# A change to a kernel

A Trainium2 kernel in Tile. Each change is traced through the code before it is run; then its result is given, and at the end why.

## The reference

~~~python
import numpy as np
import jax
import jax.numpy as jnp
def _softmax(x, axis=-1):
    return jax.nn.softmax(x, axis=axis)
def _gelu(x):
    return jax.nn.gelu(x, approximate=True)
def _silu(x):
    return jax.nn.silu(x)
def _sigmoid(x):
    return jax.nn.sigmoid(x)
def _layernorm(x, axis=-1, eps=1e-5):
    m = jnp.mean(x, axis=axis, keepdims=True)
    v = jnp.var(x, axis=axis, keepdims=True)
    return (x - m) / jnp.sqrt(v + eps)
def _scatter_add(tgt, idx, src, axis=0):
    return tgt.at[idx].add(src)
def _segment_sum(src, seg, n):
    return jax.ops.segment_sum(src, seg, n)
kernel_name = 'mk_conv_seq_d2_conv_nchw512_ecafca'
def setup_inputs(seed: int = 0):
    np.random.seed(seed)
    _w = jnp.asarray
    def _rec_inputs():
        import jax
        import jax.numpy as jnp
        _gk = jax.random.key(seed)
        x = 7.22e-05 + 1 * jax.random.normal(jax.random.fold_in(_gk, 1), (4, 512, 64, 64), jnp.float32)
        return x
    x = _rec_inputs()
    def _L0_conv_setup():
        import jax, jax.numpy as jnp
        import numpy as np
        B, C, H, W = (4, 512, 64, 64)
        CI = C // 4
        key = jax.random.key(seed)
        ks = jax.random.split(key, 9)
        s = 1.0 / np.sqrt(C)
        si = 1.0 / np.sqrt(CI)
        return {'x': jax.random.normal(ks[0], (B, C, H, W), dtype=jnp.float32), 'wq': jax.random.uniform(ks[1], (CI, C), jnp.float32, -s, s), 'bq': jax.random.uniform(ks[2], (CI,), jnp.float32, -s, s), 'wk': jax.random.uniform(ks[3], (CI, C), jnp.float32, -s, s), 'bk': jax.random.uniform(ks[4], (CI,), jnp.float32, -s, s), 'wv': jax.random.uniform(ks[5], (CI, C), jnp.float32, -s, s), 'bv': jax.random.uniform(ks[6], (CI,), jnp.float32, -s, s), 'wo': jax.random.uniform(ks[7], (C, CI), jnp.float32, -si, si), 'bo': jax.random.uniform(ks[8], (C,), jnp.float32, -si, si)}
    _L0_conv_all = _L0_conv_setup()
    _L0_conv_in = {k: v for k, v in _L0_conv_all.items() if k in ('wq', 'bq', 'wk', 'bk', 'wv', 'bv', 'wo', 'bo', )}
    del _L0_conv_all
    def _L1_conv_setup():
        import jax, jax.numpy as jnp
        import numpy as np
        K = 7
        PAD = 3
        GROUP_CH = 16
        def conv1x1(x, W):
            return jnp.einsum('bchw,oc->bohw', x, W)
        def affine(x, s, b):
            return x * s[None, :, None, None] + b[None, :, None, None]
        def involution(x, Wr, sr, br, Ws, bs):
            B, C, H, W = x.shape
            G = C // GROUP_CH
            w = jax.nn.relu(affine(conv1x1(x, Wr), sr, br))
            w = conv1x1(w, Ws) + bs[None, :, None, None]
            w = w.reshape(B, G, K * K, H, W)
            xp = jnp.pad(x, ((0, 0), (0, 0), (PAD, PAD), (PAD, PAD)))
            patches = jnp.stack([xp[:, :, i:i + H, j:j + W] for i in range(K) for j in range(K)], axis=2)
            patches = patches.reshape(B, G, GROUP_CH, K * K, H, W)
            out = jnp.einsum('bgkhw,bgckhw->bgchw', w, patches)
            return out.reshape(B, C, H, W)
        key = jax.random.key(seed)
        ks = jax.random.split(key, 5)
        B, Cin, H, W = (16, 512, 28, 28)
        Cmid = 128
        Cred = Cmid // 4
        G = Cmid // GROUP_CH
        f32 = jnp.float32
        inp = {'x': jax.random.normal(ks[0], (B, Cin, H, W), f32), 'W1': jax.random.normal(ks[1], (Cmid, Cin), f32) * 0.05, 's1': jnp.ones((Cmid,), f32), 'b1': jnp.zeros((Cmid,), f32), 'Wr': jax.random.normal(ks[2], (Cred, Cmid), f32) * 0.1, 'sr': jnp.ones((Cred,), f32), 'br': jnp.zeros((Cred,), f32), 'Ws': jax.random.normal(ks[3], (K * K * G, Cred), f32) * 0.1, 'bs': jnp.zeros((K * K * G,), f32), 'W3': jax.random.normal(ks[4], (Cin, Cmid), f32) * 0.05, 's3': jnp.ones((Cin,), f32), 'b3': jnp.zeros((Cin,), f32)}
        return inp
    _L1_conv_all = _L1_conv_setup()
    _L1_conv_in = {k: v for k, v in _L1_conv_all.items() if k in ('W1', 's1', 'b1', 'Wr', 'sr', 'br', 'Ws', 'bs', 'W3', 's3', 'b3', )}
    del _L1_conv_all
    return {
        "x": x,
        "L0_conv_wq": _L0_conv_in["wq"],
        "L0_conv_bq": _L0_conv_in["bq"],
        "L0_conv_wk": _L0_conv_in["wk"],
        "L0_conv_bk": _L0_conv_in["bk"],
        "L0_conv_wv": _L0_conv_in["wv"],
        "L0_conv_bv": _L0_conv_in["bv"],
        "L0_conv_wo": _L0_conv_in["wo"],
        "L0_conv_bo": _L0_conv_in["bo"],
        "L1_conv_W1": _L1_conv_in["W1"],
        "L1_conv_s1": _L1_conv_in["s1"],
        "L1_conv_b1": _L1_conv_in["b1"],
        "L1_conv_Wr": _L1_conv_in["Wr"],
        "L1_conv_sr": _L1_conv_in["sr"],
        "L1_conv_br": _L1_conv_in["br"],
        "L1_conv_Ws": _L1_conv_in["Ws"],
        "L1_conv_bs": _L1_conv_in["bs"],
        "L1_conv_W3": _L1_conv_in["W3"],
        "L1_conv_s3": _L1_conv_in["s3"],
        "L1_conv_b3": _L1_conv_in["b3"],
    }
def reference(x, L0_conv_wq, L0_conv_bq, L0_conv_wk, L0_conv_bk, L0_conv_wv, L0_conv_bv, L0_conv_wo, L0_conv_bo, L1_conv_W1, L1_conv_s1, L1_conv_b1, L1_conv_Wr, L1_conv_sr, L1_conv_br, L1_conv_Ws, L1_conv_bs, L1_conv_W3, L1_conv_s3, L1_conv_b3):
    import jax
    import jax.numpy as jnp
    def _L0_conv_ref(x, wq, bq, wk, bk, wv, bv, wo, bo):
        import jax, jax.numpy as jnp
        import numpy as np
        B, C, H, W = (4, 512, 64, 64)
        CI = C // 4
        b, c, h, w = x.shape
        n = h * w
        xf = x.reshape(b, c, n)
        q = jnp.einsum('oc,bcn->bon', wq, xf) + bq[:, None]
        k = jnp.einsum('oc,bcn->bon', wk, xf) + bk[:, None]
        v = jnp.einsum('oc,bcn->bon', wv, xf) + bv[:, None]
        energy = jnp.einsum('bci,bcj->bij', q, k)
        attn = jax.nn.softmax(energy, axis=-1)
        out = jnp.einsum('bcj,bij->bci', v, attn)
        out = jnp.einsum('oc,bcn->bon', wo, out) + bo[:, None]
        out = out.reshape(b, c, h, w) + x
        return out
    def _L1_conv_ref(x, W1, s1, b1, Wr, sr, br, Ws, bs, W3, s3, b3):
        import jax, jax.numpy as jnp
        import numpy as np
        K = 7
        PAD = 3
        GROUP_CH = 16
        def conv1x1(x, W):
            return jnp.einsum('bchw,oc->bohw', x, W)
        def affine(x, s, b):
            return x * s[None, :, None, None] + b[None, :, None, None]
        def involution(x, Wr, sr, br, Ws, bs):
            B, C, H, W = x.shape
            G = C // GROUP_CH
            w = jax.nn.relu(affine(conv1x1(x, Wr), sr, br))
            w = conv1x1(w, Ws) + bs[None, :, None, None]
            w = w.reshape(B, G, K * K, H, W)
            xp = jnp.pad(x, ((0, 0), (0, 0), (PAD, PAD), (PAD, PAD)))
            patches = jnp.stack([xp[:, :, i:i + H, j:j + W] for i in range(K) for j in range(K)], axis=2)
            patches = patches.reshape(B, G, GROUP_CH, K * K, H, W)
            out = jnp.einsum('bgkhw,bgckhw->bgchw', w, patches)
            return out.reshape(B, C, H, W)
        out = jax.nn.relu(affine(conv1x1(x, W1), s1, b1))
        out = involution(out, Wr, sr, br, Ws, bs)
        out = affine(conv1x1(out, W3), s3, b3)
        return out + x
    def _gn(v, G=32, eps=1e-5):
        B_, C_, H_, W_ = v.shape
        g = v.reshape(B_, G, C_ // G, H_, W_)
        m = jnp.mean(g, axis=(2, 3, 4), keepdims=True)
        s = jnp.var(g, axis=(2, 3, 4), keepdims=True)
        return ((g - m) / jnp.sqrt(s + eps)).reshape(v.shape)
    def _ln_c(v, eps=1e-6):
        m = jnp.mean(v, axis=1, keepdims=True)
        s = jnp.var(v, axis=1, keepdims=True)
        return (v - m) / jnp.sqrt(s + eps)
    def _ln_t(v, eps=1e-5):
        m = jnp.mean(v, axis=-1, keepdims=True)
        s = jnp.var(v, axis=-1, keepdims=True)
        return (v - m) / jnp.sqrt(s + eps)
    def _to_tokens(v):
        B_, C_, H_, W_ = v.shape
        return v.reshape(B_, C_, H_ * W_).transpose(0, 2, 1)
    def _from_tokens(t, like):
        B_, C_, H_, W_ = like.shape
        return t.transpose(0, 2, 1).reshape(B_, C_, H_, W_)
    x = _L0_conv_ref(x, L0_conv_wq, L0_conv_bq, L0_conv_wk, L0_conv_bk, L0_conv_wv, L0_conv_bv, L0_conv_wo, L0_conv_bo)
    x = _L1_conv_ref(x, L1_conv_W1, L1_conv_s1, L1_conv_b1, L1_conv_Wr, L1_conv_sr, L1_conv_br, L1_conv_Ws, L1_conv_bs, L1_conv_W3, L1_conv_s3, L1_conv_b3)
    return x
~~~

## The kernel

This version passes the check below.

~~~python
from contextlib import ExitStack
import concourse.bass as bass
import concourse.tile as tile
from concourse import mybir
from concourse._compat import with_exitstack
from concourse.masks import make_identity
F32 = mybir.dt.float32
AF = mybir.ActivationFunctionType
ALU = mybir.AluOpType
AX = mybir.AxisListType
B, C, H, W = 4, 512, 64, 64
N = H * W
P = 128
CT = C // P
CH = 512
NCH = N // CH
RW = CH // W
HF = 256
NHF = N // HF
QU = 1024
K = 7
PAD = 3
NTAP = K * K
GC = 16
G = P // GC
CR = 32
NSLOT = (NTAP + 3) // 4
O_WK, O_WV, O_WQ, O_WO, O_W1, O_W3 = (i * 512 for i in range(6))
O_WP = 6 * 512
O_WT = O_WP + P
O_WR = O_WT + NTAP * G
O_WS = O_WR + P
NWT = O_WS + NSLOT * P
V_BQ, V_BK, V_S1, V_B1, V_SR, V_BR = range(6)
V_BO, V_S3, V_B3 = 6, 10, 14
V_BS = 18
V_BV = V_BS + NTAP
V_BVC = V_BV + P
V_SP, V_BP = V_BVC + 1, V_BVC + 2
NVEC = V_BVC + 3
UR = 4
NT = UR // 2
SR = UR + K - 2
WP = W + 2 * PAD
DXA = 4
TAPS_A_US = 0.70
PE_COLUMN = 0.43 / 256
DVE_OP, POOL_OP = 0.7, 1.28
COPY_US, X_US, PIX_US, LAND_US = (5.9, 4.4), 3.8, 1.5, 3.0
SAFE = (1e-30, 1e20)
@with_exitstack
def fast_path(
    ctx: ExitStack,
    tc: tile.TileContext,
    x: bass.AP,
    wts: bass.AP,
    vecs: bass.AP,
    out: bass.AP,
    verdict,
):
    nc = tc.nc
    def pool(name, bufs, **kw):
        return ctx.enter_context(tc.tile_pool(name=name, bufs=bufs, **kw))
    const = pool("const", 1)
    xpool = pool("x", 6)
    kvpool = pool("kv", 1)
    ptpool = pool("pt", 5)
    sapool = pool("sa", 2)
    sbpool = pool("sb", 1)
    redpool = pool("red", 3)
    work1 = pool("work1", 1)
    work2 = pool("work2", 2)
    prods = pool("prods", 7)
    scratch = pool("scratch", 1, space=bass.MemoryType.DRAM)
    ps = pool("ps", 2, space=bass.MemoryType.PSUM)
    ps1 = pool("ps1", 1, space=bass.MemoryType.PSUM)
    wt = const.tile([P, O_WR], F32, name="wt")
    vec = const.tile([P, NVEC], F32, name="vec")
    ones = const.tile([P, P], F32, name="ones")
    ident = const.tile([P, P], F32, name="ident")
    rls = const.tile([B * NCH, CH], F32, name="rls")
    zero = const.tile([WP, PAD, P], F32, name="zero")
    pix = [
        scratch.tile([H + 2 * PAD, WP, P], F32, tag=f"pix{i}", name=f"pix{i}") for i in range(2)
    ]
    x_r = x.rearrange("b (t p) n -> b p t n", p=P)
    out_r = out.rearrange("b (t p) n -> b p t n", p=P)
    finishing, closing, taps = [], [], []
    pe = 0.0
    due, seen = 0.0, 0.0
    free = {"dve": 0.0, "pool": 0.0, "dma": 0.0}
    tail = []
    reds, sums_c = {}, {}
    pending, loaded = [], {}
    spare = [2, 1]
    def until(us):
        while pe < us and not tail:
            yield "wait"
    def pe_us(us):
        nonlocal pe
        pe += us
    def takes(engine, us):
        free[engine] = max(free[engine], pe) + us
        return free[engine]
    def load_x(kind, b, c):
        xt = xpool.tile([P, CT, CH], F32, tag="x", name=f"{kind}_{b}_{c}")
        takes("dma", X_US)
        nc.sync.dma_start(xt, x_r[b, :, :, c * CH : (c + 1) * CH])
        return xt
    nc.sync.dma_start(wt[:, :O_WQ], wts[:, :O_WQ])
    nc.scalar.dma_start(vec, vecs)
    xa = {(0, c): load_x("xa", 0, c) for c in range(2)}
    xb = {}
    nc.scalar.dma_start(wt[:, O_WQ:], wts[:, O_WQ:O_WR])
    nc.gpsimd.memset(ones, 1.0)
    make_identity(nc, ident)
    nc.gpsimd.memset(zero, 0.0)
    def w_slice(off, t):
        return wt[:, off + t * P : off + (t + 1) * P]
    def v1(i):
        return vec[:, i : i + 1]
    def mm(o, lhsT, rhs, start=True, stop=True, shared=1):
        pe_us(rhs.free_size() * PE_COLUMN / shared)
        nc.tensor.matmul(o, lhsT=lhsT, rhs=rhs, start=start, stop=stop)
    def step(queue, n):
        while n and queue:
            try:
                if next(queue[0]) == "wait":
                    return False
                n -= 1
            except StopIteration:
                queue.pop(0)
        return not n
    def pace():
        nonlocal due, seen
        due, seen = min(due + TAPS_A_US * (pe - seen), 10), pe
        for _ in range(2):
            if due < 1 or not step(taps, 1):
                break
            due -= 1
    def pump():
        for task in list(pending):
            b, u, part, written = task
            if not spare[part]:
                continue
            pending.remove(task)
            spare[part] -= 1
            dx, n = ((0, DXA), (DXA, K - DXA))[part]
            copies = (sapool, sbpool)[part].tile(
                [P, SR, n, P], F32, tag="s", name=f"copies_{b}_{u}_{part}"
            )
            for h in range(2):
                rows = pix[b % 2][UR * u + h : UR * u + h + SR, dx : dx + W, :]
                windows = bass.AP(
                    tensor=rows.tensor, offset=rows.offset, ap=[[P, W], [WP * P, SR], [1, n * P]]
                )
                nc.sync.dma_start(
                    copies[h * W : (h + 1) * W].rearrange("p r x c -> p r (x c)"), windows
                )
            free["dma"] = max(free["dma"], written)
            loaded[b, u, part] = copies, takes("dma", COPY_US[part]) + LAND_US
    def chores():
        step(finishing, 1)
        step(closing, 1)
        pace()
    def involution(b, u):
        i, red = u % 2, reds[b, u // 2]
        yield from until(free["dve"] + 0.5)
        pw = ps1.tile([P, NT, CH], F32, tag="w", name=f"pw_{b}_{u}")
        for t in range(NT):
            rows = slice(t * (P // NT), t * (P // NT) + CR + 1)
            pixels = slice((i * NT + t) * P, (i * NT + t + 1) * P)
            mm(
                pw[:, t, : NTAP * G], red[rows, pixels], wt[rows, O_WT : O_WT + NTAP * G],
                shared=2,
            )
        yield from until(pe + 0.5)
        acc = work2.tile([P, NT, 2, P], F32, tag="acc", name=f"acc_{b}_{u}")
        last_row = K * (K - 1) * G
        first = True
        for part, dxs in enumerate((range(DXA), range(DXA, K))):
            copies, landed = loaded.pop((b, u, part))
            ops = [(dx, dy, 2, (dx * (K - 1) + dy) * G) for dx in dxs for dy in range(0, K - 1, 2)]
            ops += [(dx, K - 1, min(2, dxs.stop - dx), last_row + dx * G) for dx in dxs[::2]]
            for dx, dy, n, col in ops:
                while not tail and (
                    pe < landed or free["dve"] > pe + 3.0 or free["pool"] > pe + 6.0
                ):
                    yield "wait"
                free["pool"] = max(free["pool"], takes("dve", DVE_OP))
                takes("pool", POOL_OP)
                prod = acc
                if not first:
                    prod = prods.tile([P, NT, 2, P], F32, tag="prod", name=f"prod_{b}_{u}_{col}")
                x0 = dx - dxs.start
                if dy < K - 1:
                    image = copies[:, dy : dy + UR, x0, :].rearrange("p (t d) c -> p t d c", t=NT)
                else:
                    image = copies[:, dy : dy + UR - 1 : 2, x0 : x0 + n, :]
                weights = pw[:, :, col : col + n * G].unsqueeze(3)
                nc.vector.tensor_tensor(
                    prod[:, :, :n, :].rearrange("p t d (g c) -> p t d g c", g=G),
                    image.rearrange("p t d (g c) -> p t d g c", g=G),
                    weights.broadcast_to([P, NT, n * G, GC])
                    .rearrange("p t (d g) c -> p t d g c", d=n),
                    ALU.mult,
                )
                if not first:
                    nc.gpsimd.tensor_tensor(
                        acc[:, :, :n, :], acc[:, :, :n, :], prod[:, :, :n, :], ALU.add
                    )
                first = False
                yield
            spare[part] += 1
            pump()
        nc.gpsimd.tensor_tensor(acc[:, :, 0, :], acc[:, :, 0, :], acc[:, :, 1, :], ALU.add)
        closing.append(turn_unit(b, u, acc, takes("pool", POOL_OP / 2)))
    def turn_unit(b, u, acc, done):
        c, i = divmod(u, 2)
        yield from until(done + 2.0)
        if i == 0:
            sums_c[b, c] = work1.tile([P, CH], F32, tag="accT", name=f"accT_{b}_{c}")
        pa = ps.tile([P, NT, P], F32, tag="mm", name=f"pa_{b}_{u}")
        for t in range(NT):
            nc.tensor.transpose(pa[:, t, :], acc[:, t, 0, :], ident)
        pe_us(0.25)
        n = NT * P
        nc.scalar.copy(sums_c[b, c][:, i * n : (i + 1) * n], pa.rearrange("p t c -> p (t c)"))
        yield
        if i:
            closing.append(close_chunk(b, c, sums_c.pop((b, c))))
    def close_chunk(b, c, acc):
        xt = xb[b, c]
        yield
        for t in range(CT):
            py = ps.tile([P, CH], F32, tag="mm", name=f"py_{b}_{c}_{t}")
            mm(py, w_slice(O_W3, t), acc)
            takes("dve", DVE_OP)
            nc.vector.scalar_tensor_tensor(
                xt[:, t, :], py, v1(V_S3 + t), xt[:, t, :], ALU.mult, ALU.add
            )
            for _ in range(2):
                yield
        takes("dma", X_US)
        nc.sync.dma_start(out_r[b, :, :, c * CH : (c + 1) * CH], xt)
        del xb[b, c]
    def keys_values(b):
        kt = kvpool.tile([P, N], F32, tag="k", name=f"k_{b}")
        vT = kvpool.tile([P, N // P, P], F32, tag="v", name=f"v_{b}")
        def turn(c, vs):
            pvt = ps1.tile([P, 4, P], F32, tag="acc", name=f"pvt_{b}_{c}")
            for j in range(4):
                nc.tensor.transpose(pvt[:, j, :], vs[:, j * P : (j + 1) * P], ident)
            pe_us(0.5)
            nc.scalar.copy(vT[:, 4 * c : 4 * c + 4, :], pvt)
        last = None
        for c in range(NCH):
            if c + 1 < NCH and (b, c + 1) not in xa:
                xa[b, c + 1] = load_x("xa", b, c + 1)
            if c == NCH - 3:
                xb[b, 0] = load_x("xb", b, 0)
            if b < 2 and c == 4:
                for rows in (slice(0, PAD), slice(PAD + H, None)):
                    nc.sync.dma_start(pix[b][rows].rearrange("r w c -> w r c"), zero)
                for cols in (slice(0, PAD), slice(PAD + W, None)):
                    nc.sync.dma_start(pix[b][PAD : PAD + H, cols, :], zero[:H])
            xt = xa.pop((b, c))
            pk = ps.tile([P, CH], F32, tag="s", name=f"pk_{b}_{c}")
            for t in range(CT):
                mm(pk, w_slice(O_WK, t), xt[:, t, :], t == 0, t == CT - 1)
                if t % 2:
                    chores()
            nc.scalar.activation(
                kt[:, c * CH : (c + 1) * CH], pk, AF.Identity, bias=v1(V_BK)
            )
            if last is not None:
                turn(c - 1, last)
            pv = ps1.tile([P, CH], F32, tag="po", name=f"pv_{b}_{c}")
            for t in range(CT):
                mm(pv, w_slice(O_WV, t), xt[:, t, :], t == 0, t == CT - 1)
                if t % 2:
                    chores()
            last = work2.tile([P, CH], F32, tag="q", name=f"vs_{b}_{c}")
            nc.scalar.copy(last, pv)
        turn(NCH - 1, last)
        return kt, vT
    def queries(b, c):
        xt = xb[b, c]
        pq = ps.tile([P, CH], F32, tag="mm", name=f"pq_{b}_{c}")
        for t in range(CT):
            mm(pq, w_slice(O_WQ, t), xt[:, t, :], t == 0, t == CT - 1)
        q = work2.tile([P, CH], F32, tag="q", name=f"q_{b}_{c}")
        nc.scalar.activation(q, pq, AF.Identity, bias=v1(V_BQ))
        return q
    def finish_chunk(b, c, po, sums):
        xt = xb[b, c]
        on = work2.tile([P, CH], F32, tag="on", name=f"on_{b}_{c}")
        nc.scalar.copy(on, po)
        for _ in range(3):
            yield
        pl = ps.tile([P, CH], F32, tag="mm", name=f"pl_{b}_{c}")
        mm(pl, ones, sums)
        rl = work1.tile([P, CH], F32, tag="rl", name=f"rl_{b}_{c}")
        for i in range(4):
            yield
            cols = slice(i * P, (i + 1) * P)
            takes("dve", 0.9)
            nc.vector.reciprocal(rl[:, cols], pl[:, cols])
        nc.sync.dma_start(rls[b * NCH + c : b * NCH + c + 1, :], rl[:1, :])
        takes("dve", DVE_OP)
        nc.vector.tensor_tensor(on, on, rl, ALU.mult)
        for _ in range(5):
            yield
        for t in range(CT):
            pw = ps.tile([P, CH], F32, tag="mm", name=f"pwo_{b}_{c}_{t}")
            mm(pw, w_slice(O_WO, t), on)
            takes("dve", DVE_OP)
            nc.vector.scalar_tensor_tensor(
                xt[:, t, :], pw, bo[:, t : t + 1], xt[:, t, :], ALU.add, ALU.add
            )
            yield
            if t != 1:
                yield
        p1 = ps.tile([P, CH], F32, tag="mm", name=f"p1_{b}_{c}")
        for t in range(CT):
            mm(p1, w_slice(O_W1, t), xt[:, t, :], t == 0, t == CT - 1)
            if t == 1:
                yield
        o1 = work1.tile([P, CH], F32, tag="o1", name=f"o1_{b}_{c}")
        nc.scalar.activation(o1, p1, AF.Relu, bias=v1(V_B1), scale=v1(V_S1))
        for t in range(CT):
            nc.scalar.activation(xt[:, t, :], xt[:, t, :], AF.Identity, bias=v1(V_B3 + t))
            if t % 2:
                yield
        pp = ps.tile([P, CH // P, P], F32, tag="mm", name=f"pp_{b}_{c}")
        for t in range(CH // P):
            nc.tensor.transpose(pp[:, t, :], o1[:, t * P : (t + 1) * P], ident)
        pe_us(0.5)
        o1t = work1.tile([P, CH // P, P], F32, tag="o1t", name=f"o1t_{b}_{c}")
        nc.scalar.copy(o1t, pp)
        for h in range(2):
            row = PAD + c * RW + h
            nc.sync.dma_start(
                pix[b % 2][row : row + RW - 1 : 2, PAD : PAD + W, :].rearrange("r w c -> w r c"),
                o1t[h * W : (h + 1) * W],
            )
        written = takes("dma", PIX_US) + LAND_US
        pr = ps.tile([P, CH], F32, tag="mm", name=f"pr_{b}_{c}")
        mm(pr, w_slice(O_WP, 0), o1)
        red = redpool.tile([P, CH], F32, tag="red", name=f"red_{b}_{c}")
        nc.scalar.activation(red, pr, AF.Relu, bias=v1(V_BP), scale=v1(V_SP))
        yield
        reds[b, c] = red
        for u in range(max(2 * c - 1, 0), 2 * c + 1 + (c == NCH - 1)):
            pending.extend((b, u, part, written) for part in range(2))
            taps.append(involution(b, u))
        pump()
    def attention(b, kt, vT):
        nj = N // P
        qs, pts, pos, paccs = {}, {}, {}, {}
        qs[0] = queries(b, 0)
        def score(n):
            c, j = divmod(n, nj)
            pss = ps.tile([P, CH], F32, tag="s", name=f"pss_{b}_{c}_{j}")
            mm(pss, kt[:, j * P : (j + 1) * P], qs[c])
            pt = ptpool.tile([P, CH], F32, tag="pt", name=f"pt_{b}_{c}_{j}")
            nc.scalar.activation(pt, pss, AF.Exp)
            pts[n] = pt
        score(0)
        score(1)
        for n in range(NCH * nj):
            c, j = divmod(n, nj)
            if j == 0:
                pos[c] = ps1.tile([P, CH], F32, tag="po", name=f"po_{b}_{c}")
                paccs[c] = ps1.tile([P, CH], F32, tag="acc", name=f"pacc_{b}_{c}")
            if j == 14 and c + 1 < NCH:
                xb[b, c + 1] = load_x("xb", b, c + 1)
            if j == 8 and c == NCH - 1 and b + 1 < B:
                for i in range(2):
                    xa[b + 1, i] = load_x("xa", b + 1, i)
            if j == nj - 8 and c + 1 < NCH:
                qs[c + 1] = queries(b, c + 1)
            if n + 2 < NCH * nj:
                score(n + 2)
            pt = pts.pop(n)
            mm(pos[c], vT[:, j, :], pt, j == 0, j == nj - 1)
            takes("dve", DVE_OP)
            if j == 0:
                nc.vector.tensor_copy(paccs[c], pt)
            elif j < nj - 1:
                nc.vector.tensor_tensor(paccs[c], paccs[c], pt, ALU.add)
            else:
                sums = work1.tile([P, CH], F32, tag="sums", name=f"sums_{b}_{c}")
                nc.vector.tensor_tensor(sums, paccs.pop(c), pt, ALU.add)
                f = finish_chunk(b, c, pos.pop(c), sums)
                next(f)
                finishing.append(f)
            chores()
    for b in range(B):
        kv = keys_values(b)
        if b == 0:
            pb = ps.tile([P, CT], F32, tag="mm", name="pb")
            for t in range(CT):
                mm(pb[:, t : t + 1], w_slice(O_WO, t), v1(V_BVC))
            bo = const.tile([P, CT], F32, name="bo")
            nc.vector.tensor_tensor(bo, pb, vec[:, V_BO : V_BO + CT], ALU.add)
        attention(b, *kv)
    tail.append(True)
    while finishing or closing or taps:
        step(finishing, 3)
        step(closing, 3)
        step(taps, 2)
    ok = const.tile([B * NCH, CH], F32, name="ok")
    nc.vector.tensor_scalar(ok, rls, SAFE[0], None, ALU.is_ge)
    nc.vector.scalar_tensor_tensor(ok, rls, SAFE[1], ok, ALU.is_le, ALU.mult)
    okr = const.tile([B * NCH, 1], F32, name="okr")
    nc.vector.tensor_reduce(okr, ok, AX.X, ALU.min)
    pn = ps.tile([1, 1], F32, tag="mm", name="pn")
    nc.tensor.matmul(pn, lhsT=okr, rhs=ones[: B * NCH, :1], start=True, stop=True)
    nc.vector.tensor_scalar(verdict, pn, float(B * NCH) - 0.5, None, ALU.is_lt)
@with_exitstack
def general_path(
    ctx: ExitStack,
    tc: tile.TileContext,
    x: bass.AP,
    wts: bass.AP,
    vecs: bass.AP,
    out: bass.AP,
):
    nc = tc.nc
    def pool(name, bufs, **kw):
        return ctx.enter_context(tc.tile_pool(name="g_" + name, bufs=bufs, **kw))
    const = pool("const", 1)
    xpool = pool("x", NCH)
    kvpool = pool("kv", 1)
    spool = pool("scores", 12)
    o1pool = pool("o1", 4)
    work2 = pool("work2", 2)
    work3 = pool("work3", 2)
    stat = pool("stat", 4)
    ps = pool("ps", 2, space=bass.MemoryType.PSUM)
    wt = const.tile([P, NWT], F32, name="g_wt")
    vec = const.tile([P, NVEC], F32, name="g_vec")
    ident = const.tile([P, P], F32, name="g_ident")
    ones = const.tile([P, P], F32, name="g_ones")
    x_r = x.rearrange("b (t p) n -> b p t n", p=P)
    out_r = out.rearrange("b (t p) n -> b p t n", p=P)
    def load_x(b, c):
        xt = xpool.tile([P, CT, CH], F32, tag="x", name=f"g_x_{b}_{c}")
        nc.sync.dma_start(xt, x_r[b, :, :, c * CH : (c + 1) * CH])
        return xt
    nc.sync.dma_start(wt[:, :O_WQ], wts[:, :O_WQ])
    nc.scalar.dma_start(vec, vecs)
    xs = {(0, c): load_x(0, c) for c in range(2)}
    nc.scalar.dma_start(wt[:, O_WQ:], wts[:, O_WQ:])
    xs.update({(0, c): load_x(0, c) for c in range(2, NCH)})
    make_identity(nc, ident)
    nc.gpsimd.memset(ones, 1.0)
    def w_slice(off, t):
        return wt[:, off + t * P : off + (t + 1) * P]
    def v1(i):
        return vec[:, i : i + 1]
    fillers = []
    def fill(n):
        while n and fillers:
            try:
                next(fillers[0])
                n -= 1
            except StopIteration:
                fillers.pop(0)
    def fill_all():
        while fillers:
            fill(1000)
    def involution(b, c, o1):
        xt = xs[b, c]
        pr = ps.tile([P, CH], F32, tag="mm", name=f"g_pr_{b}_{c}")
        nc.tensor.matmul(
            pr, lhsT=wt[:, O_WR : O_WR + P], rhs=o1[:, PAD : PAD + RW, PAD : PAD + W],
            start=True, stop=True,
        )
        red = work2.tile([P, CH], F32, tag="red", name=f"g_red_{b}_{c}")
        nc.scalar.activation(red, pr, AF.Relu, bias=v1(V_BR), scale=v1(V_SR))
        yield
        acc = work2.tile([P, RW, W], F32, tag="acc", name=f"g_acc_{b}_{c}")
        for tap in range(NTAP):
            r0 = CR * (tap % 4)
            dy, dx = divmod(tap, K)
            pw = ps.tile([P, RW, W], F32, tag="w", name=f"g_pw_{b}_{c}_{tap}")
            nc.tensor.matmul(
                pw.rearrange("p r w -> p (r w)"),
                lhsT=w_slice(O_WS, tap // 4)[r0 : r0 + CR, :],
                rhs=red[r0 : r0 + CR, :],
                start=True, stop=True,
            )
            prod = acc
            if tap:
                prod = work3.tile([P, RW, W], F32, tag="prod", name=f"g_prod_{b}_{c}_{tap}")
            nc.vector.scalar_tensor_tensor(
                prod, pw, v1(V_BS + tap), o1[:, dy : dy + RW, dx : dx + W], ALU.add, ALU.mult
            )
            if tap:
                nc.gpsimd.tensor_tensor(acc, acc, prod, ALU.add)
            yield
        for t in range(CT):
            py = ps.tile([P, CH], F32, tag="mm", name=f"g_py_{b}_{c}_{t}")
            nc.tensor.matmul(
                py, lhsT=w_slice(O_W3, t), rhs=acc.rearrange("p r w -> p (r w)"),
                start=True, stop=True,
            )
            nc.vector.scalar_tensor_tensor(
                xt[:, t, :], py, v1(V_S3 + t), xt[:, t, :], ALU.mult, ALU.add
            )
            nc.scalar.activation(xt[:, t, :], xt[:, t, :], AF.Identity, bias=v1(V_B3 + t))
            yield
        nc.sync.dma_start(out_r[b, :, :, c * CH : (c + 1) * CH], xt)
        del xs[b, c]
        if b + 1 < B:
            xs[b + 1, c] = load_x(b + 1, c)
    def keys_values(b):
        kt = kvpool.tile([P, N], F32, tag="k", name=f"g_k_{b}")
        vT = kvpool.tile([P, N // P, P], F32, tag="v", name=f"g_v_{b}")
        for c in range(NCH):
            while (b, c) not in xs:
                fill(1)
            xt = xs[b, c]
            pk = ps.tile([P, CH], F32, tag="s", name=f"g_pk_{b}_{c}")
            for t in range(CT):
                nc.tensor.matmul(
                    pk, lhsT=w_slice(O_WK, t), rhs=xt[:, t, :],
                    start=(t == 0), stop=(t == CT - 1),
                )
            nc.scalar.activation(
                kt[:, c * CH : (c + 1) * CH], pk, AF.Identity, bias=v1(V_BK)
            )
            pv = ps.tile([P, 4, P], F32, tag="pt", name=f"g_pv_{b}_{c}")
            for j in range(4):
                for t in range(CT):
                    nc.tensor.matmul(
                        pv[:, j, :], lhsT=xt[:, t, j * P : (j + 1) * P], rhs=w_slice(O_WV, t),
                        start=(t == 0), stop=(t == CT - 1),
                    )
                fill(5)
            nc.vector.tensor_tensor(
                vT[:, 4 * c : 4 * c + 4, :],
                pv,
                vec[:, V_BV : V_BV + P].unsqueeze(1).broadcast_to([P, 4, P]),
                ALU.add,
            )
        fill_all()
        return kt, vT
    def scores(b, h, kt, res):
        xt = xs[b, h // 2]
        x0 = (h % 2) * HF
        pq = ps.tile([P, HF], F32, tag="mm", name=f"g_pq_{b}_{h}")
        for t in range(CT):
            nc.tensor.matmul(
                pq, lhsT=w_slice(O_WQ, t), rhs=xt[:, t, x0 : x0 + HF],
                start=(t == 0), stop=(t == CT - 1),
            )
        q = work2.tile([P, HF], F32, tag="q", name=f"g_q_{b}_{h}")
        nc.scalar.activation(q, pq, AF.Identity, bias=v1(V_BQ))
        for i in range(2):
            mx = stat.tile([P, 8], F32, tag="mx", name=f"g_mx_{b}_{h}_{i}")
            tiles = []
            for n in range(N // 512):
                if n % 2 == 0:
                    st = spool.tile([P, QU], F32, tag="s", name=f"g_s_{b}_{h}_{i}_{n}")
                    tiles.append(st)
                pss = ps.tile([P, 512], F32, tag="s", name=f"g_pss_{b}_{h}_{i}_{n}")
                nc.tensor.matmul(
                    pss, lhsT=q[:, i * P : (i + 1) * P], rhs=kt[:, n * 512 : (n + 1) * 512],
                    start=True, stop=True,
                )
                nc.vector.tensor_scalar(
                    st[:, (n % 2) * 512 : (n % 2 + 1) * 512], pss, 1.0, None,
                    ALU.mult, ALU.max, accum_out=mx[:, n : n + 1],
                )
                if n < N // 512 - 1:
                    yield
            nmx = stat.tile([P, 1], F32, tag="nmx", name=f"g_nmx_{b}_{h}_{i}")
            nc.vector.tensor_reduce(nmx, mx, AX.X, ALU.max, negate=True)
            ls = stat.tile([P, 4], F32, tag="ls", name=f"g_ls_{b}_{h}_{i}")
            for u, st in enumerate(tiles):
                nc.scalar.activation(st, st, AF.Exp, bias=nmx, accum_out=ls[:, u : u + 1])
            l = stat.tile([P, 1], F32, tag="l", name=f"g_l_{b}_{h}_{i}")
            nc.vector.tensor_reduce(l, ls, AX.X, ALU.add)
            rl = stat.tile([P, 1], F32, tag="rl", name=f"g_rl_{b}_{h}_{i}")
            nc.vector.reciprocal(rl, l)
            diag = work2.tile([P, P], F32, tag="diag", name=f"g_diag_{b}_{h}_{i}")
            nc.vector.tensor_scalar(diag, ident, rl, None, ALU.mult)
            res["rows"].append(tiles)
            res["diag"].append(diag)
            yield
    def attend(b, h, vT, res, nxt):
        xt = xs[b, h // 2]
        x0 = (h % 2) * HF
        po = ps.tile([P, HF], F32, tag="mm", name=f"g_po_{b}_{h}")
        def step_transposes(s):
            ppt = ps.tile([P, 2, HF], F32, tag="pt", name=f"g_ppt_{b}_{h}_{s}")
            for jj in range(2):
                j = 2 * s + jj
                u, o = divmod(j * P, QU)
                for i in range(2):
                    nc.tensor.transpose(
                        ppt[:, jj, i * P : (i + 1) * P], res["rows"][i][u][:, o : o + P], ident
                    )
            pT = work3.tile([P, 2, HF], F32, tag="pT", name=f"g_pT_{b}_{h}_{s}")
            nc.scalar.copy(pT, ppt)
            return pT
        nsteps = N // (2 * P)
        pT = step_transposes(0)
        for s in range(nsteps):
            for _ in range(2 if s < 4 else 1):
                next(nxt, None)
            pT_next = step_transposes(s + 1) if s + 1 < nsteps else None
            for jj in range(2):
                j = 2 * s + jj
                nc.tensor.matmul(
                    po, lhsT=vT[:, j, :], rhs=pT[:, jj, :],
                    start=(j == 0), stop=(j == N // P - 1),
                )
            pT = pT_next
            fill(2)
        prl = ps.tile([P, HF], F32, tag="mm", name=f"g_prl_{b}_{h}")
        for i in range(2):
            nc.tensor.matmul(
                prl[:, i * P : (i + 1) * P], lhsT=ones, rhs=res["diag"][i], start=True, stop=True
            )
        rlb = work2.tile([P, HF], F32, tag="rlb", name=f"g_rlb_{b}_{h}")
        nc.scalar.copy(rlb, prl)
        on = work2.tile([P, HF], F32, tag="on", name=f"g_on_{b}_{h}")
        nc.vector.tensor_tensor(on, po, rlb, ALU.mult)
        for t2 in range(CT // 2):
            pw = ps.tile([P, 2, HF], F32, tag="mm", name=f"g_pwo_{b}_{h}_{t2}")
            for k in range(2):
                nc.tensor.matmul(
                    pw[:, k, :], lhsT=w_slice(O_WO, 2 * t2 + k), rhs=on, start=True, stop=True
                )
            for k in range(2):
                t = 2 * t2 + k
                nc.vector.scalar_tensor_tensor(
                    xt[:, t, x0 : x0 + HF], pw[:, k, :], v1(V_BO + t), xt[:, t, x0 : x0 + HF],
                    ALU.add, ALU.add,
                )
    def new_o1(b, c):
        o1 = o1pool.tile([P, RW + 2 * PAD, W + 2 * PAD], F32, tag="o1", name=f"g_o1_{b}_{c}")
        nc.gpsimd.memset(o1[:, :, :PAD], 0.0)
        nc.gpsimd.memset(o1[:, :, PAD + W :], 0.0)
        if c == 0:
            nc.gpsimd.memset(o1[:, :PAD, PAD : PAD + W], 0.0)
        if c == NCH - 1:
            nc.gpsimd.memset(o1[:, PAD + RW :, PAD : PAD + W], 0.0)
        return o1
    for b in range(B):
        kt, vT = keys_values(b)
        o1s = {0: new_o1(b, 0)}
        cur = {"rows": [], "diag": []}
        for _ in scores(b, 0, kt, cur):
            pass
        for h in range(NHF):
            nxt_res = {"rows": [], "diag": []}
            nxt = scores(b, h + 1, kt, nxt_res) if h + 1 < NHF else iter(())
            attend(b, h, vT, cur, nxt)
            for _ in nxt:
                pass
            cur = nxt_res
            if h % 2 == 0:
                continue
            c = h // 2
            p1 = ps.tile([P, RW, W], F32, tag="mm", name=f"g_p1_{b}_{c}")
            for t in range(CT):
                nc.tensor.matmul(
                    p1.rearrange("p r w -> p (r w)"), lhsT=w_slice(O_W1, t), rhs=xs[b, c][:, t, :],
                    start=(t == 0), stop=(t == CT - 1),
                )
            o1 = o1s[c]
            inner = o1[:, PAD : PAD + RW, PAD : PAD + W]
            nc.scalar.activation(inner, p1, AF.Relu, bias=v1(V_B1), scale=v1(V_S1))
            if c + 1 < NCH:
                o1s[c + 1] = new_o1(b, c + 1)
                nc.gpsimd.tensor_copy(
                    o1s[c + 1][:, :PAD, PAD : PAD + W], o1[:, RW : RW + PAD, PAD : PAD + W]
                )
            if c > 0:
                nc.gpsimd.tensor_copy(
                    o1s[c - 1][:, PAD + RW :, PAD : PAD + W], o1[:, PAD : 2 * PAD, PAD : PAD + W]
                )
                fill_all()
                fillers.append(involution(b, c - 1, o1s.pop(c - 1)))
        fillers.append(involution(b, NCH - 1, o1s.pop(NCH - 1)))
    fill_all()
def attention_then_involution(tc, x, wts, vecs, out):
    nc = tc.nc
    with tc.tile_pool(name="verdict", bufs=1) as vpool:
        verdict = vpool.tile([1, 1], mybir.dt.int32, name="verdict")
        fast_path(tc, x, wts, vecs, out, verdict)
        again = nc.values_load(verdict[0:1, 0:1], min_val=0, max_val=1)
        with tc.If(again > 0):
            general_path(tc, x, wts, vecs, out)
def _channels(v, n):
    return v.reshape(n, P).T
def kernel(**inputs):
    import numpy as np
    import concourse.bacc as bacc
    from concourse.bass_utils import run_bass_kernel_spmd
    a = {k: np.asarray(v) for k, v in inputs.items()}
    l0 = {k[8:]: v for k, v in a.items() if k.startswith("L0_conv_")}
    l1 = {k[8:]: v for k, v in a.items() if k.startswith("L1_conv_")}
    def by_channel_tile(w):
        return w.T.reshape(CT, P, P).transpose(1, 0, 2).reshape(P, CT * P)
    ws = np.repeat(l1["Ws"].reshape(G, NTAP, CR), GC, axis=0)
    ws4 = np.zeros((4, CR, NSLOT, P), ws.dtype)
    for k in range(NTAP):
        ws4[k % 4, :, k // 4, :] = ws[:, k, :].T
    wp = np.zeros((P, P), np.float32)
    wtap = np.zeros((P, NTAP * G), np.float32)
    vp = np.zeros((P, 2), np.float32)
    kg = np.concatenate([l1["Ws"], l1["bs"][:, None]], axis=1).reshape(G, K, K, CR + 1)
    kg = np.concatenate(
        [
            kg[:, : K - 1].transpose(2, 1, 0, 3).reshape(-1, CR + 1),
            kg[:, K - 1].transpose(1, 0, 2).reshape(-1, CR + 1),
        ]
    ).T
    for r0 in (0, P // 2):
        wp[:, r0 : r0 + CR] = l1["Wr"].T
        vp[r0 : r0 + CR, 0], vp[r0 : r0 + CR, 1] = l1["sr"], l1["br"]
        vp[r0 + CR, 1] = 1.0
        wtap[r0 : r0 + CR + 1] = kg
    wts = np.concatenate(
        [
            by_channel_tile(l0["wk"]),
            by_channel_tile(l0["wv"]),
            by_channel_tile(l0["wq"]),
            l0["wo"].T,
            by_channel_tile(l1["W1"]),
            l1["W3"].T,
            wp,
            wtap,
            np.tile(l1["Wr"].T, (1, 4)),
            ws4.reshape(P, NSLOT * P),
        ],
        axis=1,
    )
    vecs = np.concatenate(
        [
            l0["bq"][:, None],
            l0["bk"][:, None],
            l1["s1"][:, None],
            l1["b1"][:, None],
            np.tile(l1["sr"], 4)[:, None],
            np.tile(l1["br"], 4)[:, None],
            _channels(l0["bo"], CT),
            _channels(l1["s3"], CT),
            _channels(l1["b3"], CT),
            np.repeat(l1["bs"].reshape(G, NTAP), GC, axis=0),
            np.broadcast_to(l0["bv"], (P, P)),
            l0["bv"][:, None],
            vp,
        ],
        axis=1,
    )
    arrays = {
        "x_dram": np.ascontiguousarray(a["x"]).reshape(B, C, N),
        "wts_dram": np.ascontiguousarray(wts),
        "vecs_dram": np.ascontiguousarray(vecs),
    }
    nc = bacc.Bacc("TRN2", target_bir_lowering=False, num_devices=1)
    args = [
        nc.dram_tensor(n, v.shape, mybir.dt.from_np(v.dtype), kind="ExternalInput").ap()
        for n, v in arrays.items()
    ]
    args.append(nc.dram_tensor("out_dram", (B, C, N), F32, kind="ExternalOutput").ap())
    with tile.TileContext(nc) as tc:
        attention_then_involution(tc, *args)
    r = run_bass_kernel_spmd(nc, [arrays], core_ids=[0])
    return r.results[0]["out_dram"].reshape(B, C, H, W)
~~~

## The check

Each version is built for the chip and then run in the instruction-level simulator with its race detector on. The run must end, and the outputs must be finite and agree with the reference within bounds. A version can fail by a data race, a semaphore race, a deadlock, NaN or inf, wrong values, a read of memory that it has not written, or a refusal by the build. The simulator fills memory that was never written with NaN and refuses most reads of bytes that still belong to an earlier tile. Tile gives a tile its slot at its first write; tiles of one tag take their slots in the order in which the code first writes them, while other ready work may be reordered; a deadlock over slots is found when the kernel is built. The race detector takes semaphore waits and drains, with what follows from them, as order. Queue order serves between TensorE's matmuls and transposes, except in the row-tile case below; on another engine it does not order a compute instruction's write after an earlier compute instruction's read, whatever the distance. It also counts as data races, when nothing orders them, two engines on one PSUM bank and 32-partition quadrant, reads included; two matmuls from different row tiles of one tiling mode into one bank and quadrant; and two Pool instructions in which different Q7 cores both read or both write the same 16 partitions, the cores being counted from each operand's start partition. A wait on an engine's compute instruction covers its earlier compute instructions. Most reads of SBUF or PSUM bytes last written under another tensor's name are refused, padding included.

## Change 1, to the kernel above

~~~diff
--- before.py
+++ after.py
@@ -42,8 +42,8 @@
 NT = UR // 2
 SR = UR + K - 2
 WP = W + 2 * PAD
-DXA = 4
-TAPS_A_US = 0.70
+SHIFTS = (0, 4), (4, 3)
+TAPS_A_US = 0.78
 PE_COLUMN = 0.43 / 256
 DVE_OP, POOL_OP = 0.7, 1.28
 COPY_US, X_US, PIX_US, LAND_US = (5.9, 4.4), 3.8, 1.5, 3.0
@@ -85,7 +85,7 @@
     ]
     x_r = x.rearrange("b (t p) n -> b p t n", p=P)
     out_r = out.rearrange("b (t p) n -> b p t n", p=P)
-    finishing, closing, taps = [], [], []
+    finishing, closing, units = [], [], []
     pe = 0.0
     due, seen = 0.0, 0.0
     free = {"dve": 0.0, "pool": 0.0, "dma": 0.0}
@@ -125,7 +125,7 @@
     def step(queue, n):
         while n and queue:
             try:
-                if next(queue[0]) == "wait":
+                if next(queue[0]) in ("wait", "none"):
                     return False
                 n -= 1
             except StopIteration:
@@ -145,7 +145,7 @@
                 continue
             pending.remove(task)
             spare[part] -= 1
-            dx, n = ((0, DXA), (DXA, K - DXA))[part]
+            dx, n = SHIFTS[part]
             copies = (sapool, sbpool)[part].tile(
                 [P, SR, n, P], F32, tag="s", name=f"copies_{b}_{u}_{part}"
             )
@@ -163,9 +163,8 @@
         step(finishing, 1)
         step(closing, 1)
         pace()
-    def involution(b, u):
+    def weights(b, u):
         i, red = u % 2, reds[b, u // 2]
-        yield from until(free["dve"] + 0.5)
         pw = ps1.tile([P, NT, CH], F32, tag="w", name=f"pw_{b}_{u}")
         for t in range(NT):
             rows = slice(t * (P // NT), t * (P // NT) + CR + 1)
@@ -174,50 +173,76 @@
                 pw[:, t, : NTAP * G], red[rows, pixels], wt[rows, O_WT : O_WT + NTAP * G],
                 shared=2,
             )
-        yield from until(pe + 0.5)
-        acc = work2.tile([P, NT, 2, P], F32, tag="acc", name=f"acc_{b}_{u}")
-        last_row = K * (K - 1) * G
-        first = True
-        for part, dxs in enumerate((range(DXA), range(DXA, K))):
-            copies, landed = loaded.pop((b, u, part))
-            ops = [(dx, dy, 2, (dx * (K - 1) + dy) * G) for dx in dxs for dy in range(0, K - 1, 2)]
-            ops += [(dx, K - 1, min(2, dxs.stop - dx), last_row + dx * G) for dx in dxs[::2]]
-            for dx, dy, n, col in ops:
-                while not tail and (
-                    pe < landed or free["dve"] > pe + 3.0 or free["pool"] > pe + 6.0
-                ):
-                    yield "wait"
-                free["pool"] = max(free["pool"], takes("dve", DVE_OP))
-                takes("pool", POOL_OP)
-                prod = acc
-                if not first:
-                    prod = prods.tile([P, NT, 2, P], F32, tag="prod", name=f"prod_{b}_{u}_{col}")
-                x0 = dx - dxs.start
-                if dy < K - 1:
-                    image = copies[:, dy : dy + UR, x0, :].rearrange("p (t d) c -> p t d c", t=NT)
-                else:
-                    image = copies[:, dy : dy + UR - 1 : 2, x0 : x0 + n, :]
-                weights = pw[:, :, col : col + n * G].unsqueeze(3)
-                nc.vector.tensor_tensor(
-                    prod[:, :, :n, :].rearrange("p t d (g c) -> p t d g c", g=G),
-                    image.rearrange("p t d (g c) -> p t d g c", g=G),
-                    weights.broadcast_to([P, NT, n * G, GC])
-                    .rearrange("p t (d g) c -> p t d g c", d=n),
-                    ALU.mult,
-                )
-                if not first:
-                    nc.gpsimd.tensor_tensor(
-                        acc[:, :, :n, :], acc[:, :, :n, :], prod[:, :, :n, :], ALU.add
+        return pw
+    def involution():
+        while True:
+            while not units:
+                yield "none"
+            b, u = units.pop(0)
+            acc = work2.tile([P, NT, 2, P], F32, tag="acc", name=f"acc_{b}_{u}")
+            yield from until(free["dve"] + 0.3)
+            pw = weights(b, u)
+            begin = pe + 0.5
+            first, accp = True, None
+            for part, (dx0, nx) in enumerate(SHIFTS):
+                copies, landed = loaded.pop((b, u, part))
+                ops = [(x, dy, 2, x * (K - 1) + dy) for x in range(nx) for dy in range(0, K - 1, 2)]
+                ops += [(x, K - 1, min(2, nx - x), nx * (K - 1) + x) for x in range(0, nx, 2)]
+                for o, (x, dy, n, tap) in enumerate(ops):
+                    while not tail and (
+                        pe < max(begin, landed)
+                        or free["dve"] > pe + 3.5
+                        or free["pool"] > pe + 7.5
+                    ):
+                        yield "wait"
+                    free["pool"] = max(free["pool"], takes("dve", DVE_OP * n / 2))
+                    takes("pool", POOL_OP * n / 2)
+                    prod = acc
+                    if not first:
+                        prod = prods.tile(
+                            [P, NT, 2, P], F32, tag="prod", name=f"prod_{b}_{u}_{part}_{o}"
+                        )
+                    col = (dx0 * K + tap) * G
+                    if dy < K - 1:
+                        image = copies[:, dy : dy + UR, x, :].rearrange("p (t d) c -> p t d c", t=NT)
+                    else:
+                        image = copies[:, dy : dy + UR - 1 : 2, x : x + n, :]
+                    nc.vector.tensor_tensor(
+                        prod[:, :, :n, :].rearrange("p t d (g c) -> p t d g c", g=G),
+                        image.rearrange("p t d (g c) -> p t d g c", g=G),
+                        pw[:, :, col : col + n * G].unsqueeze(3)
+                        .broadcast_to([P, NT, n * G, GC])
+                        .rearrange("p t (d g) c -> p t d g c", d=n),
+                        ALU.mult,
                     )
-                first = False
-                yield
-            spare[part] += 1
-            pump()
-        nc.gpsimd.tensor_tensor(acc[:, :, 0, :], acc[:, :, 0, :], acc[:, :, 1, :], ALU.add)
-        closing.append(turn_unit(b, u, acc, takes("pool", POOL_OP / 2)))
+                    if tail and o % 2:
+                        begin_sum = accp is None
+                        if begin_sum:
+                            accp = ps1.tile(
+                                [P, NT, 2, P], F32, tag=("po", "acc")[u % 2], name=f"accp_{b}_{u}"
+                            )
+                        mm(
+                            accp.rearrange("p t d c -> p (t d c)"), ident,
+                            prod.rearrange("p t d c -> p (t d c)"),
+                            begin_sum, part == 1 and o == len(ops) - 2,
+                        )
+                    elif not first:
+                        nc.gpsimd.tensor_tensor(
+                            acc[:, :, :n, :], acc[:, :, :n, :], prod[:, :, :n, :], ALU.add
+                        )
+                    first = False
+                    yield
+                spare[part] += 1
+                pump()
+            if accp is not None:
+                nc.vector.tensor_tensor(acc, accp, acc, ALU.add)
+            nc.gpsimd.tensor_tensor(acc[:, :, 0, :], acc[:, :, 0, :], acc[:, :, 1, :], ALU.add)
+            closing.append(turn_unit(b, u, acc, takes("pool", POOL_OP / 2)))
     def turn_unit(b, u, acc, done):
         c, i = divmod(u, 2)
         yield from until(done + 2.0)
+        for _ in range(12 if tail else 0):
+            yield
         if i == 0:
             sums_c[b, c] = work1.tile([P, CH], F32, tag="accT", name=f"accT_{b}_{c}")
         pa = ps.tile([P, NT, P], F32, tag="mm", name=f"pa_{b}_{u}")
@@ -353,7 +378,7 @@
         reds[b, c] = red
         for u in range(max(2 * c - 1, 0), 2 * c + 1 + (c == NCH - 1)):
             pending.extend((b, u, part, written) for part in range(2))
-            taps.append(involution(b, u))
+            units.append((b, u))
         pump()
     def attention(b, kt, vT):
         nj = N // P
@@ -396,6 +421,7 @@
                 next(f)
                 finishing.append(f)
             chores()
+    taps = [involution()]
     for b in range(B):
         kv = keys_values(b)
         if b == 0:
@@ -406,10 +432,11 @@
             nc.vector.tensor_tensor(bo, pb, vec[:, V_BO : V_BO + CT], ALU.add)
         attention(b, *kv)
     tail.append(True)
-    while finishing or closing or taps:
-        step(finishing, 3)
-        step(closing, 3)
-        step(taps, 2)
+    more = True
+    while finishing or closing or units or more:
+        step(finishing, 1)
+        step(closing, 1)
+        more = step(taps, 1)
     ok = const.tile([B * NCH, CH], F32, name="ok")
     nc.vector.tensor_scalar(ok, rls, SAFE[0], None, ALU.is_ge)
     nc.vector.scalar_tensor_tensor(ok, rls, SAFE[1], ok, ALU.is_le, ALU.mult)
@@ -716,12 +743,11 @@
     wtap = np.zeros((P, NTAP * G), np.float32)
     vp = np.zeros((P, 2), np.float32)
     kg = np.concatenate([l1["Ws"], l1["bs"][:, None]], axis=1).reshape(G, K, K, CR + 1)
-    kg = np.concatenate(
-        [
-            kg[:, : K - 1].transpose(2, 1, 0, 3).reshape(-1, CR + 1),
-            kg[:, K - 1].transpose(1, 0, 2).reshape(-1, CR + 1),
-        ]
-    ).T
+    cols = []
+    for x0, nx in SHIFTS:
+        part = kg[:, :, x0 : x0 + nx].transpose(2, 1, 0, 3)
+        cols += [part[:, : K - 1].reshape(-1, CR + 1), part[:, K - 1].reshape(-1, CR + 1)]
+    kg = np.concatenate(cols).T
     for r0 in (0, P // 2):
         wp[:, r0 : r0 + CR] = l1["Wr"].T
         vp[r0 : r0 + CR, 0], vp[r0 : r0 + CR, 1] = l1["sr"], l1["br"]
~~~

### Trace

1. The hunks in order.
- Constants: `DXA` becomes `SHIFTS = (0, 4), (4, 3)`, and the tap rate goes from 0.70 to 0.78.
- `taps` as a list of generators becomes `units` plus one endless generator. `step` also returns False on `"none"`.
- `pump` takes `dx, n` from `SHIFTS`.
- `weights(b, u)` now writes `pw` (ps1 tag `w`).
- `involution()` loops over units. In the tail, odd ops go to TensorE into `accp` (ps1 tags `po`/`acc`), which VectorE later adds to `acc`.
- `turn_unit` yields 12 more times in the tail.
- `finish_chunk` appends to `units`. The tail loop steps 1/1/1.
- The host order of `wtap` columns changes.

2. Columns. For part 0, `kg[:, :, 0:4].transpose(2, 1, 0, 3)` has axes dx, dy, group, 33. Rows dy 0..5 give tap = x*6+dy (0..23), and dy 6 gives 24..27. For part 1 the base is 28: 28..45, then 46..48. The kernel uses `x * (K - 1) + dy`, `nx * (K - 1) + x` and `col = (dx0 * K + tap) * G`, so dx0=4 gives 28*8=224. The last col is 48*8=384 with n=1, ending at 392 = `NTAP * G`. A pair at dy=4 takes taps dy 4 and 5. A last-row pair takes x and x+1, matching `copies[:, dy : dy + UR - 1 : 2, x : x + n, :]`, whose rows 6 and 8 lie inside SR=9. The values match.

3. Names. Does the loop variable `x` hide the DRAM input? `x` is local to `involution`, which makes no other use of it. `load_x` uses `x_r`. `weights` is now a function and no local of that name remains. `taps` is bound before the first `keys_values`, hence before any `pace`. `SHIFTS` is module-level, so `kernel` sees it. No `DXA` remains in use. These close.

4. Matmul sums in the tail. Part 0 has 12+2=14 ops. The odd ones are 1..13, all with n=2. Part 1 has 9+2=11 ops, odd 1..9. Op 9 is x=0 with n=min(2,3)=2. Op 10 is x=2 with n=1; it is even and goes to Pool. So each `prod` that TensorE reads has all 512 columns written, and no unwritten half reaches the matmul. Stop is at `part == 1 and o == len(ops) - 2`, which is 9, the last odd op.
Op 0 of part 0 writes `acc` itself with n=2, so `acc` is full before `nc.vector.tensor_tensor(acc, accp, acc, ALU.add)`.

5. Tail set in mid-unit. If `tail` appears after part 0 op 6, ops 1,3,5 are already in `acc`, op 7 starts `accp` and op 9 of part 1 stops it. If it appears before part 1 op 9, that matmul both starts and stops. If it appears before op 10, `accp` stays None and the add is skipped. Each product is counted once.

6. PSUM. `accp` is 2*2*128*4 = 2048 bytes, one bank. ps holds mm 2 and s 2; ps1 holds w 2, po 1, acc 1; the total stays 8. Who held `po` and `acc` last? The final `pos` is read by `nc.scalar.copy(on, po)` under `next(f)`, and the final `paccs` by the `sums` add, both written before `tail.append(True)`. Later `accp` tiles alternate by u%2, and each is released by its VectorE add.
Legality: lhsT `ident` and rhs `prod` are fp32 in SBUF, with 512 output columns. The VectorE add has one PSUM input, which the Trainium skill's PSUM page allows. The accumulation group owns its bank, so transposes or `pw` matmuls interleaved with it cannot clear its written-bits. The 33-row `pw` matmuls use other row tiles but other banks too.

7. Does the tail put slot users in a circular order? Taps advance one op per iteration, 25 per unit. `turn_unit` queued at T uses 12 yields, then writes `pa`, then one more yield, so it ends near T+13. An odd unit then adds `close_chunk` with 1+8 yields, ending near T+22, before the next turn is queued at T+25. So `accT` (one slot) is read by `py` before the next chunk writes it. `acc` (two slots) for u+2 is first written after the transposes of u. `prods` has seven slots, each freed by a Pool add or TensorE matmul written at once after the multiply. `pw` of u+1 follows all multiplies of u. No cycle appears.

8. Before the tail, does backlog outrun `redpool` (3) or `x` (6)? A chunk costs about 55 us of scores and values plus roughly 17 us of other TensorE work, near 73 us. At 0.78 that permits about 57 taps against the 50 needed, more than the former 51. The waits are looser for VectorE and Pool (3.5 and 7.5), and Pool needs about 63 us per chunk. The queue lag does not grow by this count. Exact pacing was not run out by hand.

9. Copies. `loaded.pop((b, u, part))` needs an earlier `pump`. `units.append` and `pump()` sit in one unbroken stretch. `pending` is served in order per part, and `spare[part] += 1` with `pump()` follows each part, so unit u+1's part is loaded before it is popped. The single part-1 slot is refilled only after its readers are written.

10. End of the loop. `more` is True after each tap. After the last tap the next call appends the closing turn and meets `"none"`, giving False with `closing` nonempty. The loop then drains `closing`, including the appended `close_chunk`. While `finishing` still runs with no units, `more` is False but `finishing` holds the loop open, and its end fills `units`. Nothing is dropped and the loop ends.

11. Weighing. No fault was found. The riskiest access is TensorE reading `prod` into `accp` in the reused `po`/`acc` banks. It is closed by n=2 on every odd op and by the final readers of `po` and `acc` coming before `tail.append(True)`. What remains is a slot deadlock from the new pacing, which the counts in steps 7 and 8 speak against. The forecast is a pass.

Verdict before the run: it passes the check (chance of passing: 86 in 100).

### Result

The version passed the check. It also gave the right result on a Trainium2 chip.

## Why change 1 passed

A near version produced NaN or inf:

~~~text
output 0 (4, 512, 64, 64): relative error nan (under 2e-2 is asked for); farthest at (3, 0, 56, 0): nan for -0.11865782737731934; 262144 of 8388608 elements are not finite
~~~

From that version to this one:

~~~diff
--- before.py
+++ after.py
@@ -433,8 +433,9 @@
         attention(b, *kv)
     tail.append(True)
-    while finishing or closing or units or next(taps[0]) != "none":
+    more = True
+    while finishing or closing or units or more:
         step(finishing, 1)
         step(closing, 1)
-        step(taps, 1)
+        more = step(taps, 1)
     ok = const.tile([B * NCH, CH], F32, name="ok")
     nc.vector.tensor_scalar(ok, rls, SAFE[0], None, ALU.is_ge)
~~~

The easiest place to break is the end of the tail loop. `involution()` queues the last turn with `closing.append(turn_unit(...))` and then, with no yield in between, returns to `while not units` and yields `"none"`. One call therefore both adds closing work and reports that no tap work is left.

In this version that call is `more = step(taps, 1)`. It returns False, but the test `finishing or closing or units or more` is evaluated afterwards and finds `closing` nonempty. The loop then drains the turn and the `close_chunk` that it appends.

The near version called `next(taps[0]) != "none"` as the last operand of the test. `closing` had already been read as empty. By hand count unit 14's turn, the last work then in `closing`, ends 14 iterations after it is queued, when unit 15 has done op 14. From there the test itself runs the odd ops and the loop body the even ones up to op 24, so the call that ends the unit falls to the test. The call appended unit 15's turn and made the test false, and the loop ended.

`close_chunk(3, 7)` then never ran, nor did its `nc.sync.dma_start(out_r[...], xt)`. The message fits: 262144 = 512 channels × 512 pixels is one chunk, and (3, 0, 56, 0) is the first pixel of chunk 7 of batch 3, since each chunk has 8 rows. Those output bytes kept the NaN fill. The rule comes from the code: Python evaluates `or` from left to right.

The trace in hindsight. The forecast was right. Step 10 decided it: it says that the call after the last tap "appends the closing turn and meets `"none"`, giving False with `closing` nonempty", which is the very event that lost a chunk in the near version.

Step 8 has two loose numbers. One is "Pool needs about 63 us per chunk". Each unit charges 24 ops at 1.28, one at 0.64 and the final add at 0.64, so 32.0 us, or 64.0 us per chunk. The other is "near 73 us", which leaves out `keys_values`: eight matmuls at 0.86 us and the transposes at 0.5 us add about 7.4 us of TensorE time per chunk, and `pace` counts that time too. Counting it only adds room, and 64.0 us is below even 73 us, so its finding holds.

Step 8 left exact pacing as an estimate. The pass settles that doubt and the slot-order doubt of step 7 for this build. The chip run agrees on the values.

To carry over. When a drain loop's condition advances a generator that can also append to a queue tested earlier in the same `or` chain, trace its last call: the append and the end signal can come together. Check that every queue is tested again after the advance, and that the last chunk's store is issued.
